# A change to a kernel

A Trainium2 kernel in raw Bass. Each change is traced through the code before it is run; then its result is given, and at the end why.

## The inputs

From the reference program:

~~~python
kernel_name = 'mk_seq_preln_d1_jaxref_r8_59ac3a'
~~~

The reference program's inputs, by name, type and shape:

~~~text
L0_attn_x: float32 [4, 1024, 128]
L0_attn_mask: bool [4, 256]
L0_attn_W_qk: float32 [128, 1024]
L0_attn_W_v: float32 [128, 128]
L0_attn_W_out: float32 [128, 128]
L0_attn_b_out: float32 [128]
L0_attn_conv: float32 [8, 21]
L0_ffn_ew: float32 [6, 3]
L0_ffn_act_w: float32 [6]
L0_ffn_We: float32 [20, 128, 128]
L0_ffn_be: float32 [20, 128]
L0_ffn_Wq: float32 [6, 128, 128]
L0_ffn_Wk: float32 [6, 128, 128]
L0_ffn_Wv: float32 [6, 128, 128]
L0_ffn_Wo: float32 [6, 128, 128]
L0_ffn_ln_g: float32 [128]
L0_ffn_ln_b: float32 [128]
~~~

## The kernel

This version passes the check below. Parts that the changes do not touch are left out, as marked.

~~~python
from contextlib import ExitStack
import numpy as np
import concourse.bass as bass
from concourse import mybir
F32 = mybir.dt.float32
F32R = mybir.dt.float32r
BF16 = mybir.dt.bfloat16
ACT = mybir.ActivationFunctionType
ALU = mybir.AluOpType
AX = mybir.AxisListType
P = 128
BATCH, TOK, DIM = 4, 1024, 128
HEADS, QUAD, DV = 8, 4, 16
SLOT = 32
CHUNK = 512
NCHUNK = TOK // CHUNK
KB = TOK // P
BPC = CHUNK // P
DQK = 64
MAXPOS = 10
NREL = 2 * MAXPOS + 1
SCALE_A = DQK ** -0.5
KROWS_A = 96
MROW_A = DQK
# ... lines 25 to 27 left out
NE = 512
HALF_STEPS = NCHUNK * KB
PIECES = QUAD * KB
NODES = 6
UNITS = NODES * BATCH
SCALE_B = DV ** -0.5
TERMS = ((0, 0), (0, 1), (1, 0), (1, 1), (0, 2), (2, 0))
MROW_B = DV * len(TERMS)
# ... lines 36 to 40 left out
D16 = 16
def edges():
    at, out = 0, []
# ... lines 44 to 66 left out
def program(nc, x, w_qk, w_v, w_out, b_out, conv, conv_rev, ew, act_w, We, be, Wq, Wk, Wv, Wo, ln_g, ln_b,
# ... lines 68 to 78 left out
    x_rows = x.rearrange("b (t p) d -> b p t d", p=P)
    out_rows = out.rearrange("b (t p) d -> b p t d", p=P)
    with ExitStack() as ctx:
        def psum(name, n):
            return ctx.enter_context(nc.psum_tensor(name, [P, n], F32))
        psM = [psum(f"ps_max{i}", TOK) for i in range(2)]
        psS = [psum(f"ps_score{i}", CHUNK) for i in range(2)]
        psO = psum("ps_ctx", CHUNK)
        psX = psum("ps_misc", CHUNK)
        sid = ctx.enter_context(nc.sbuf_tensor("ident_sb", [P, P], F32))
        stored = ctx.enter_context(nc.semaphore("node_stored"))
        with nc.sbuf_tensor("tab_scores", [P, 2, HEADS, WIN], F32) as tabS, \
                nc.sbuf_tensor("tab_maxima", [P, 2, HEADS, WIN], F32R) as tabM:
# ... lines 92 to 98 left out
    def sb(name, shape, dt=F32):
        return ctx.enter_context(nc.sbuf_tensor(name, shape, dt))
    def sem(name):
        return ctx.enter_context(nc.semaphore(name))
    return sb, sem
def prelude(nc, psM, psS, psX, sid, exchange, x_rows, conv, conv_rev, ew, act_w, We, be, Wq, Wk, Wv, Wo, ident,
            xnt, ext, wpd, wvd, wfd, tabS, tabM):
    EDGES = edges()
    with ExitStack() as ctx:
        sb, sem = allocators(nc, ctx)
# ... lines 109 to 134 left out
        w_in, wo_in, small_in, id_in = sem("w_in"), sem("wo_in"), sem("small_in"), sem("id_in")
# ... lines 136 to 145 left out
        with nc.Block() as block:
            @block.sync
            def _(sp):
# ... lines 149 to 176 left out
                for k in range(4):
                    first = NE // 2 - (P, MAXPOS)[k % 2] - (P - 1)
# ... lines 179 to 242 left out
            def _(dve):
# ... lines 244 to 256 left out
                for b in range(BATCH):
# ... lines 258 to 266 left out
                    nc.vector.tensor_scalar(mv[:, :, 1], mv[:, :, 1], EPS_X, None, ALU.add).then_inc(ve_ready, 1)
# ... lines 268 to 277 left out
                nc.vector.tensor_copy(bet[:], psX[:, 0:3 * NODES]).then_inc(be_copied, 1)
                dve.wait_ge(wo_in, 2 * QUAD * D16)
                for c in range(NODES):
# ... lines 281 to 286 left out
                    nc.vector.tensor_copy(wet[:], psM[1][:, 0:3 * P].rearrange("p (k n) -> p k n", k=3)).then_inc(wt_copied, 1)
# ... lines 288 to 291 left out
                    nc.vector.tensor_scalar(wvs[:, c], prod_ps[:, 2], s[2], None, ALU.mult).then_inc(wm_copied, 1)
# ... lines 293 to 296 left out
                    nc.vector.tensor_scalar(bcol[:, 0:1], psX[:, 34:35], s[2], None, ALU.mult).then_inc(wb_copied, 1)
# ... lines 298 to 303 left out
                    nc.vector.tensor_tensor(wfs[:, c, 3 * P:3 * P + 1], bsum[:, 0:1], bsum[:, 1:2],
                                            ALU.add).then_inc(wo_ready, 1)
                for n in range(4 * HEADS):
                    dve.wait_ge(tab_ready, n + 1)
                    dst = tabS[:, n // HEADS, n % HEADS] if n < 2 * HEADS else tabM[:, n // HEADS - 2, n % HEADS]
                    nc.vector.tensor_copy(dst, psS[n % 2][:, 0:WIN]).then_inc(tab_copied, 1)
                nc.vector.memset(bsum[:], 0.0).then_inc(w_done, 1)
def context_done(nc, dve, c32, den, inv, g, ring, o_copied, den_step, steady):
    copied, base = known(dve, g + 1), known(dve, 2 * g)
    dve.wait_ge(steady, 1)
    dve.wait_ge(o_copied, copied)
# ... lines 315 to 333 stand in the diff
        xnb = sb("xnb", [P, TOK])
        wqk = sb("wqk", [P, 2 * HEADS * DQK])
        wv = sb("wv_a", [P, P])
        wo = sb("wo_a", [P, 2, P])
        cb = sb("cb", [P, HEADS, NREL])
        cm = sb("cm", [P, HEADS, KB, NCHUNK])
# ... lines 340 to 353 stand in the diff
        sd = sb("sd_a", [P, BPC])
        rs = sb("rs_a", [P, BPC])
        xh = sb("xh", [P, BPC, DIM])
        nt = sb("nt", [P, CHUNK])
# ... lines 358 to 367 stand in the diff
        ve_ready, sd_ready, xh_ready = sem("a_ve_ready"), sem("a_sd_ready"), sem("a_xh_ready")
        stats_done, aggr_done, rs_done = sem("a_stats_done"), sem("a_aggr_done"), sem("a_rs_done")
# ... lines 370 to 381 stand in the diff
                sp.dma_start(xnb[:], xnt[0]).then_inc(xn_in, D16)
                sp.dma_start(wqk[:], w_qk).then_inc(w_in, D16)
                sp.dma_start(wv[:], w_v).then_inc(w_in, D16)
# ... lines 385 to 392 stand in the diff
                        h = QUAD * q + i
# ... lines 394 to 401 stand in the diff
                    sp.dma_start(x1d[one(f)].rearrange("o p t d -> (o p) t d"), x1[:]).then_inc(x1_out, D16)
                def node_store(b, c):
                    f = NCHUNK * b + c
                    sp.wait_ge(ft_copied, f + 1)
                    sp.dma_start(node[one(b), :, CHUNK * c:CHUNK * c + CHUNK].rearrange("o p n -> (o p) n"),
                                 nt[:]).then_inc(stored, D16)
# ... lines 408 to 415 stand in the diff
                        x1_store(b - 1, 1)
                    if not last:
                        sp.wait_ge(v_ready, 2 * b + 2)
                        sp.dma_start(xnb[:], xnt[one(b + 1)].rearrange("o p n -> (o p) n")).then_inc(xn_in, D16)
                    if not first:
                        node_store(b - 1, 1)
                    load_rows(b, 0)
                    maxima(2 * b + 1, 1)
                    x1_store(b, 0)
                    node_store(b, 0)
                    load_rows(b, 1)
                    if not last:
                        maxima(2 * b + 2, 0)
# ... lines 429 to 435 left out
                sp.wait_ge(x1_out, BATCH * NCHUNK * D16)
                sp.wait_ge(stored, BATCH * NCHUNK * D16)
            @block.tensor
            def _(pe):
                def project(hh, q, n):
# ... lines 441 to 448 stand in the diff
                        ins = pe.matmul(psX[:, 64 * kb:64 * kb + 64], xnb[:, P * kb:P * kb + P],
                                        wv[:, 64 * q:64 * q + 64], start=True, stop=True)
# ... lines 451 to 464 stand in the diff
                    ins.then_inc(mx_ready, 1)
                def turn_maxima(hh):
                    pe.wait_ge(mx_final, hh + 1)
                    pe.transpose(psX[0:PIECES, 0:P], mx[:], sid[:]).then_inc(mt_ready, 1)
# ... lines 469 to 481 stand in the diff
                    ins.then_inc(s_ready, 1)
                def contexts(hh, q, s):
                    kb, g = s % KB, NCHUNK * hh + s // KB
                    if s == 0:
                        pe.wait_ge(v_copied, hh + 1)
                    pe.wait_ge(exp_done, QUAD * (HALF_STEPS * hh + s + 1))
                    if kb == 0 and not (isinstance(g, int) and g == 0):
# ... lines 489 to 493 left out
                def output(b, c):
                    pe.wait_ge(cn_done, 2 * NCHUNK * b + NCHUNK + c + 1)
# ... lines 496 to 500 left out
                def turn_rows(b, c):
                    pe.wait_ge(xh_ready, NCHUNK * b + c + 1)
                    for t in range(BPC):
                        ins = pe.transpose(psX[:, P * t:P * t + P], xh[:, t], sid[:])
                    ins.then_inc(ft_ready, 1)
                def half(hh, b, q, first, last):
                    for s in range(HALF_STEPS):
                        scores(hh, q, s, 0)
                        scores(hh, q, s, 1)
                        if not last:
# ... lines 511 to 523 stand in the diff
                                    pe.wait_ge(ft_copied, NCHUNK * b + q)
                                else:
                                    pe.wait_ge(v_copied, hh + 2)
                                turn_maxima(hh + 1)
                        if s == FO[q] and not (first and q == 0):
                            if last:
                                pe.wait_ge(mt_copied, hh + 1)
                            else:
                                pe.wait_ge(v_copied, hh + 2)
                            output(b - 1 + q, 1 - q)
                        if s == FT[q] and not (first and q == 0):
                            pe.wait_ge(fo_copied, NCHUNK * b + q)
                            turn_rows(b - 1 + q, 1 - q)
# ... lines 537 to 555 stand in the diff
                pe.wait_ge(v_copied, 1)
                turn_maxima(0)
                half(0, 0, 0, True, False)
                half(1, 0, 1, True, False)
                with pe.Fori(1, BATCH - 1) as b:
                    half(2 * b, b, 0, False, False)
                    half(2 * b + 1, b, 1, False, False)
                half(2 * BATCH - 2, BATCH - 1, 0, False, False)
                half(2 * BATCH - 1, BATCH - 1, 1, False, True)
                contexts(2 * BATCH - 1, 1, HALF_STEPS - 1)
                pe.wait_ge(ft_copied, NCHUNK * BATCH - 1)
                output(BATCH - 1, 1)
                pe.wait_ge(fo_copied, NCHUNK * BATCH)
# ... lines 569 to 582 stand in the diff
                                   ACT.Identity).then_inc(v_copied, 1)
                def root(b, c):
                    act.wait_ge(ve_ready, NCHUNK * b + c + 1)
                    act.activation(sd[:], mv[:, :, 1], ACT.Sqrt).then_inc(sd_ready, 1)
                def turned(b, c):
# ... lines 588 to 591 left out
                    act.activation(nt[:], psX[:], ACT.Identity).then_inc(ft_copied, 1)
                def context_copy(g, ring):
                    act.wait_ge(pv_done, KB * (g + 1))
                    if not (isinstance(g, int) and g < 2):
                        act.wait_ge(cn_done, g - 1)
                    act.activation(c32[:, ring], psO[:], ACT.Identity).then_inc(o_copied, 1)
                def half(hh, b, q, first, last):
                    begin = first and q == 0
                    for s in range(HALF_STEPS):
                        if s % KB == 1 and not (begin and s == 1):
                            context_copy(NCHUNK * hh + s // KB - 1, (s // KB + 1) % 2)
                        if not (begin and s < 2):
                            act.wait_ge(pv_done, HALF_STEPS * hh + s - 1)
                        at = (0, NREL - 1)[side(s % KB, s // KB)[0]]
                        for i in range(QUAD):
                            n = QUAD * s + i
                            act.wait_ge(s_ready, QUAD * HALF_STEPS * hh + n + 1)
                            act.activation(pt[:, s % 2, i], psS[n % 2][:], ACT.Exp, scale=SCALE_A,
# ... lines 610 to 629 stand in the diff
                with act.Fori(1, BATCH - 1) as b:
                    half(2 * b, b, 0, False, False)
                    half(2 * b + 1, b, 1, False, False)
                half(2 * BATCH - 2, BATCH - 1, 0, False, False)
                half(2 * BATCH - 1, BATCH - 1, 1, False, True)
                context_copy(2 * NCHUNK * BATCH - 1, 1)
                root(BATCH - 1, 1)
# ... lines 637 to 648 stand in the diff
                        dve.wait_ge(mx_final, hh)
                    nc.vector.tensor_reduce(mx2[:, p], psM[p % 2][:].rearrange("p (c n) -> p c n", c=NCHUNK), AX.X,
                                            ALU.max).then_inc(mx_done, 1)
                def maxima_final(hh, q):
                    dve.wait_ge(mx_done, PIECES * (hh + 1))
                    nc.vector.tensor_tensor(mx3[:], mx2[:], cm[:, QUAD * q:QUAD * q + QUAD].rearrange(
                        "p i t c -> p (i t) c"), ALU.add).then_inc(mx_biased, 1)
                    dve.wait_ge(mx_biased, hh + 1)
                    if not (isinstance(hh, int) and hh == 0):
                        dve.wait_ge(mt_ready, hh)
                    nc.vector.tensor_reduce(mx[:], mx3[:], AX.X, ALU.max).then_inc(mx_final, 1)
# ... lines 660 to 677 stand in the diff
                    ins.then_inc(stats_done, 1)
                    dve.wait_ge(consts, 1)
                    dve.wait_ge(stats_done, f + 1)
                    for t in range(BPC):
# ... lines 682 to 684 left out
                    nc.vector.tensor_scalar(mv[:, :, 1], mv[:, :, 1], EPS_X, None, ALU.add).then_inc(ve_ready, 1)
                def rows_norm(b, c):
# ... lines 687 to 690 left out
                    for t in range(BPC):
                        ins = nc.vector.tensor_scalar(xh[:, t], x1[:, t], mv[:, t, 0:1], rs[:, t:t + 1],
                                                      ALU.subtract, ALU.mult)
                    ins.then_inc(xh_ready, 1)
                def half(hh, b, q, first, last):
                    begin = first and q == 0
                    for s in range(HALF_STEPS):
                        if not last:
# ... lines 699 to 706 stand in the diff
                                turned_maxima(hh + 1)
                        if s % KB == 1 and not (begin and s == 1):
# ... lines 709 to 730 stand in the diff
                    for c in range(NCHUNK):
                        ins = nc.vector.tensor_scalar(cm[:, :, t, c], cb[:, :, (NREL - 1, 0)[side(t, c)[0]]], 1.0 / SCALE_A, None,
# ... lines 733 to 739 stand in the diff
                turned_maxima(0)
                half(0, 0, 0, True, False)
                half(1, 0, 1, True, False)
                with dve.Fori(1, BATCH - 1) as b:
                    half(2 * b, b, 0, False, False)
                    half(2 * b + 1, b, 1, False, False)
# ... lines 746 to 752 stand in the diff
            def _(pool):
                def normalise(hh, q, c):
                    g = NCHUNK * hh + c
# ... lines 756 to 769 stand in the diff
    return slice(i, i + 1) if isinstance(i, int) else bass.ds(i, 1)
def graph(nc, psM, psS, psO, psX, sid, wpd, wvd, wfd, node, partd, stored):
    with ExitStack() as ctx:
        sb, sem = allocators(nc, ctx)
        qs = [sb(f"qs{i}", [KROWS_B, HEADS, TOK], BF16) for i in range(2)]
        ks = [sb(f"ks{i}", [P, HEADS, TOK], BF16) for i in range(2)]
        vs = [sb(f"vs{i}", [P, KB, HEADS, SLOT]) for i in range(2)]
        pt = sb("pt_b", [P, 2, QUAD, CHUNK])
        part = sb("part", [P, 2, 3, TOK], BF16)
        full = sb("full", [P, 2, TOK])
        rest = sb("rest", [P, CHUNK])
        xq, xk, xv, xf = sb("xq", [P, TOK]), sb("xk", [P, TOK]), sb("xv", [P, TOK]), sb("xf", [P, TOK])
        wp, wv, wf = sb("wp", [P, WP_COLS]), sb("wv_b", [P, P]), sb("wf", [P, WF_COLS])
# ... lines 783 to 789 stand in the diff
        ones = sem("b_ones")
        minus = sem("b_minus")
        p_in, v_in, f_in = sem("b_p_in"), sem("b_v_in"), sem("b_f_in")
        pj_ready, pj_copied, split_done, rest_done = (
# ... lines 794 to 797 left out
        mx_ready, mx_done = sem("b_mx_ready"), sem("b_mx_done")
        mt_ready, mt_copied, mp_step, mp_done = sem("b_mt_ready"), sem("b_mt_copied"), sem("b_mp_step"), sem("b_mp_done")
        mrow = [sem("b_mrow0"), sem("b_mrow1")]
        s_ready, exp_done, pv_done = sem("b_s_ready"), sem("b_exp_done"), sem("b_pv_done")
        o_copied, den_step, rec_ready, cn_done = sem("b_o_copied"), sem("b_den_step"), sem("b_rec_ready"), sem("b_cn_done")
        fin_ready, fin_copied = sem("b_fin_ready"), sem("b_fin_copied")
        PJ = 2 * NCHUNK
        NS = QUAD * UNIT_STEPS
        NM = 2 * PIECES
        NG = 2 * NCHUNK
# ... lines 808 to 810 left out
        V_STEP = {6: 0, 7: 1}
# ... lines 812 to 815 left out
        with nc.Block() as block:
            @block.sync
            def _(sp):
                def row(t, i):
# ... lines 820 to 822 left out
                def load_projection(w):
                    used, there = at(PJ * w), at(NCHUNK * D16 * (w + 1))
                    c, query_at = at(w // BATCH), at(w)
                    key_at = at(w % BATCH + w // (5 * BATCH) * BATCH)
                    if not is_first(w):
                        sp.wait_ge(pj_copied, used)
                    sp.wait_ge(stored, there)
                    sp.dma_start(wp[:], row(wpd, c)).then_inc(p_in, D16)
                    sp.dma_start(xq[:], row(node, query_at)).then_inc(p_in, D16)
                    sp.dma_start(xk[:], row(node, key_at)).then_inc(p_in, D16)
                def load_values(w):
                    used, there = at(2 * w), at(NCHUNK * D16 * (w + 1))
                    c, value_at = at(w // BATCH), at((w // BATCH + 1) // 2 * BATCH + w % BATCH)
                    if not is_first(w):
                        sp.wait_ge(v_ready, used)
                    sp.wait_ge(stored, there)
                    sp.dma_start(wv[:], row(wvd, c)).then_inc(v_in, D16)
                    sp.dma_start(xv[:], row(node, value_at)).then_inc(v_in, D16)
                def load_residual(u):
                    used, c, query_at = at(NCHUNK * u), at(u // BATCH), at(u)
                    if not is_first(u):
                        sp.wait_ge(fin_copied, used)
                    sp.dma_start(wf[:], row(wfd, c)).then_inc(f_in, D16)
# ... lines 846 to 860 left out
                def maxima_rows(w, par, q):
                    sp.wait_ge(mp_done, 2 * w + q + 1)
                    for k in range(3):
                        dst = qs[par][MROW_B + k:MROW_B + k + 1, QUAD * q:QUAD * q + QUAD, :]
# ... lines 865 to 909 left out
            def _(pe):
                def project(w, n):
                    qk, c = n // NCHUNK, n % NCHUNK
                    if n == 0:
                        pe.wait_ge(p_in, 3 * D16 * (w + 1))
                    pe.matmul(psX[:], wp[:, P * qk:P * qk + P], (xq, xk)[qk][:, CHUNK * c:CHUNK * c + CHUNK],
                              start=True, stop=True).then_inc(pj_ready, 1)
                def values(w, n):
                    if n == 0:
                        pe.wait_ge(v_in, 2 * D16 * (w + 1))
                    for t in range(BPC):
                        kb = BPC * n + t
# ... lines 922 to 924 left out
                def maxima(w, par, p):
                    h, qb = p // KB, p % KB
# ... lines 927 to 938 left out
                def scores(u, par, s, i):
# ... lines 940 to 944 left out
                    h, qc, kb = QUAD * (s // HALF_STEPS) + i, s // KB % NCHUNK, s % KB
# ... lines 946 to 948 left out
                def contexts(u, par, s):
                    kb, g = s % KB, s // KB
# ... lines 951 to 1045 left out
            def _(act):
                def project(w, n):
                    qk, c = n // NCHUNK, n % NCHUNK
                    cols = slice(CHUNK * c, CHUNK * c + CHUNK)
                    act.wait_ge(pj_ready, PJ * w + n + 1)
                    if n == 0 and not is_first(w):
                        act.wait_ge(stacked[1], STACK * w)
                    act.activation(full[:, qk, cols], psX[:], ACT.Identity, bias=wp[:, 2 * P + qk:2 * P + qk + 1])
                    act.activation(part[:, qk, 0, cols], psX[:], ACT.Identity,
                                   bias=wp[:, 2 * P + qk:2 * P + qk + 1]).then_inc(pj_copied, 1)
# ... lines 1056 to 1078 left out
                def unit(u, par, look):
                    for s in range(UNIT_STEPS):
# ... lines 1081 to 1087 left out
                        for i in range(QUAD):
                            n = QUAD * s + i
                            act.wait_ge(s_ready, NS * u + n + 1)
# ... lines 1091 to 1107 left out
                act.wait_ge(ones, 1)
# ... lines 1109 to 1123 left out
            def _(dve):
                def maxima(w, p):
                    dve.wait_ge(mx_ready, NM * w + p + 1)
                    if p % PIECES == 0 and not is_first(w):
                        dve.wait_ge(mt_ready, 2 * w - 1 + p // PIECES)
                    nc.vector.tensor_reduce(mx[:, p:p + 1], psM[p % 2][:], AX.X, ALU.max).then_inc(mx_done, 1)
                def unit(u, par, look):
                    for s in range(UNIT_STEPS):
                        if look >= 1:
                            for p in range(PER_STEP * s, PER_STEP * (s + 1)):
                                maxima(u + 1, p)
                        if s in GROUP_STEP and not (is_first(u) and s == 1):
                            g = GROUP_STEP[s] - 1
# ... lines 1137 to 1143 stand in the diff
                for i in range(2):
                    ins = nc.vector.memset(ks[i][MROW_B:P], -1.0)
                ins.then_inc(minus, 1)
# ... lines 1147 to 1149 left out
                with dve.Fori(0, PAIRS) as i:
                    unit(2 * i + 1, 1, 2)
                    unit(2 * i + 2, 0, 2)
                unit(UNITS - 3, 1, 2)
# ... lines 1154 to 1160 stand in the diff
                    qk, c = n // NCHUNK, n % NCHUNK
                    cols = slice(CHUNK * c, CHUNK * c + CHUNK)
                    pool.wait_ge(pj_copied, PJ * w + n + 1)
                    if not (is_first(w) and n == 0):
                        pool.wait_ge(split_done, PJ * w + n)
                    nc.gpsimd.tensor_tensor(part[:, qk, 1, cols], full[:, qk, cols], part[:, qk, 0, cols],
                                            ALU.subtract)
                    nc.gpsimd.tensor_tensor(rest[:], full[:, qk, cols], part[:, qk, 0, cols],
                                            ALU.subtract).then_inc(rest_done, 1)
                    pool.wait_ge(rest_done, PJ * w + n + 1)
                    nc.gpsimd.tensor_tensor(part[:, qk, 2, cols], rest[:], part[:, qk, 1, cols],
                                            ALU.subtract).then_inc(split_done, 1)
                def split_maxima(w, q):
                    pool.wait_ge(mt_copied, 2 * w + q + 1)
                    nc.gpsimd.tensor_tensor(mpart[:, 1], m32[:], mpart[:, 0], ALU.subtract)
                    nc.gpsimd.tensor_tensor(mrest[:], m32[:], mpart[:, 0], ALU.subtract).then_inc(mp_step, 1)
                    pool.wait_ge(mp_step, 2 * w + q + 1)
                    nc.gpsimd.tensor_tensor(mpart[:, 2], mrest[:], mpart[:, 1], ALU.subtract).then_inc(mp_done, 1)
                def normalise(u, g):
# ... lines 1180 to 1186 stand in the diff
                        normalise(u - 1, NG - 1)
                    split_maxima(u, 1)
                    if look >= 2:
                        split(u + 2, 0)
                    normalise(u, 0)
# ... lines 1192 to 1210 left out
def finish(nc, psM, sid, node, x1d, ln_g, ln_b, out_rows):
    with ExitStack() as ctx:
        sb, sem = allocators(nc, ctx)
        nin = sb("nin", [P, 2, TOK])
        x1 = sb("x1_c", [P, 2, KB, DIM])
# ... lines 1216 to 1228 left out
        with nc.Block() as block:
            @block.sync
            def _(sp):
                for k, w in enumerate((ln_g, ln_b)):
                    sp.dma_start(gb[:, k], w.rearrange("(o n) -> o n", o=1).to_broadcast([P, DIM])).then_inc(gb_in, D16)
                for b in range(BATCH):
                    if b >= 2:
                        sp.wait_ge(y_ready, b - 1)
                    sp.dma_start(nin[:, b % 2], node[UNITS + b]).then_inc(n_in[b % 2], D16)
                    for c in range(NCHUNK):
                        sp.dma_start(x1[:, b % 2, BPC * c:BPC * c + BPC], x1d[NCHUNK * b + c]).then_inc(x_in[b % 2], D16)
# ... lines 1240 to 1307 left out
~~~

## The check

Each version is built for the chip and then run in the instruction-level simulator with its race detector on. The run must end, and the outputs must be finite and agree with the reference within bounds. A version can fail by a data race, a semaphore race, a deadlock, NaN or inf, wrong values, a read of memory that it has not written, or a refusal by the build. The simulator fills memory that was never written with NaN and refuses most reads of bytes that still belong to an earlier tile. The race detector takes semaphore waits and drains, with what follows from them, as order. Queue order serves between TensorE's matmuls and transposes, except in the row-tile case below; on another engine it does not order a compute instruction's write after an earlier compute instruction's read, whatever the distance. It also counts as data races, when nothing orders them, two engines on one PSUM bank and 32-partition quadrant, reads included; two matmuls from different row tiles of one tiling mode into one bank and quadrant; and two Pool instructions in which different Q7 cores both read or both write the same 16 partitions, the cores being counted from each operand's start partition. A wait on an engine's compute instruction covers its earlier compute instructions. Most reads of SBUF or PSUM bytes last written under another tensor's name are refused, padding included.

## Change 1, to the kernel above

~~~diff
--- before.py
+++ after.py
@@ -315,19 +315,23 @@
     link = chain(dve, den_step, base)
     link(nc.vector.transpose(den[:], c32[:, ring]))
     nc.vector.reciprocal(inv[:], den[:].rearrange("p (k r) -> p k r", r=SLOT)[:, :, DV]).then_inc(den_step, 1)
-def context_inverse(nc, dve, rec, inv, g, ring, rec_ready, den_step, steady):
+def context_inverse(nc, dve, rec, inv, g, cn_done, rec_ready, den_step, steady):
     there = known(dve, 2 * g + 2)
+    if not (isinstance(g, int) and g == 0):
+        used = known(dve, g)
     dve.wait_ge(steady, 1)
     dve.wait_ge(den_step, there)
-    nc.vector.transpose(rec[:, ring], inv[:].unsqueeze(2).to_broadcast([P, CHUNK // SLOT, SLOT])).then_inc(rec_ready, 1)
+    if not (isinstance(g, int) and g == 0):
+        dve.wait_ge(cn_done, used)
+    nc.vector.transpose(rec[:], inv[:].unsqueeze(2).to_broadcast([P, CHUNK // SLOT, SLOT])).then_inc(rec_ready, 1)
 def first_attention(nc, psM, psS, psO, psX, sid, x_rows, w_qk, w_v, w_out, b_out, conv, xnt, x1d, node, tabS, tabM,
                     stored):
     with ExitStack() as ctx:
         sb, sem = allocators(nc, ctx)
-        q1 = [sb(f"q1_{q}", [KROWS_A, QUAD, TOK]) for q in range(2)]
-        k1 = [sb(f"k1_{q}", [KROWS_A, QUAD, TOK]) for q in range(2)]
-        qr = sb("qr", [KROWS_A, QUAD, TOK], F32R)
-        kr = sb("kr", [KROWS_A, QUAD, TOK], F32R)
+        khl = [sb(f"khl_{q}", [P, QUAD, TOK], F32R) for q in range(2)]
+        qhh = [sb(f"qhh_{q}", [P, QUAD, TOK], F32R) for q in range(2)]
+        qlm = [sb(f"qlm_{q}", [KROWS_A, QUAD, TOK], F32R) for q in range(2)]
+        khm = sb("khm", [KROWS_A, QUAD, TOK], F32R)
         vs = [sb(f"vs_{q}", [P, KB, QUAD, SLOT]) for q in range(2)]
         pt = sb("pt", [P, 2, QUAD, CHUNK])
         idr = sb("idr", [P, P], F32R)
@@ -340,14 +344,13 @@
         mx2 = sb("mx2", [P, PIECES, NCHUNK])
         mx3 = sb("mx3", [P, PIECES, NCHUNK])
         mx = sb("mx_a", [P, PIECES])
-        m32 = sb("m32_a", [PIECES, P])
+        mhl = sb("mhl", [PIECES, 2, P], F32R)
         c32 = sb("c32_a", [P, 2, CHUNK])
         den = sb("den_a", [P, CHUNK])
         inv = sb("inv_a", [P, CHUNK // SLOT])
-        rec = sb("rec_a", [P, 2, CHUNK])
+        rec = sb("rec_a", [P, CHUNK])
         cn = sb("cn_a", [P, 2, NCHUNK, CHUNK])
-        xr = sb("xr", [P, BPC, DIM])
-        bo = sb("bo", [P, BPC, DIM])
+        bo = sb("bo", [P, DIM])
         x1 = sb("x1", [P, BPC, DIM])
         stats = sb("stats_a", [P, BPC, 6])
         mv = sb("mv_a", [P, BPC, 2])
@@ -358,10 +361,11 @@
         w_in, zeroed, cb_in = sem("a_w_in"), sem("a_zeroed"), sem("a_cb_in")
         consts = sem("a_consts")
         xn_in, xr_in = sem("a_xn_in"), sem("a_xr_in")
-        pj_ready, pj_copied, r_done = sem("a_pj_ready"), sem("a_pj_copied"), sem("a_r_done")
+        pj_ready, pj_high, pj_low, q_twice, k_again = (
+            sem("a_pj_ready"), sem("a_pj_high"), sem("a_pj_low"), sem("a_q_twice"), sem("a_k_again"))
         v_ready, v_copied = sem("a_v_ready"), sem("a_v_copied")
         mx_ready, mx_done, mx_biased, mx_final = sem("a_mx_ready"), sem("a_mx_done"), sem("a_mx_biased"), sem("a_mx_final")
-        mt_ready, mt_copied, mrow = sem("a_mt_ready"), sem("a_mt_copied"), sem("a_mrow")
+        mt_ready, mt_high, mt_copied, mrow = sem("a_mt_ready"), sem("a_mt_high"), sem("a_mt_copied"), sem("a_mrow")
         s_ready, exp_done, pv_done = sem("a_s_ready"), sem("a_exp_done"), sem("a_pv_done")
         o_copied, den_step, rec_ready, cn_done = sem("a_o_copied"), sem("a_den_step"), sem("a_rec_ready"), sem("a_cn_done")
         fo_ready, fo_copied, x1_ready, x1_out = sem("a_fo_ready"), sem("a_fo_copied"), sem("a_x1_ready"), sem("a_x1_out")
@@ -370,12 +374,16 @@
         ft_ready, ft_copied = sem("a_ft_ready"), sem("a_ft_copied")
         PJ = 8
         PJ_ORDER = [(qk, j, c) for j in range(2) for qk in range(2) for c in range(NCHUNK)]
-        V_STEP, MT_STEP, FIRST_M, M_PER = 4, 14, 3, 3
+        TWICE_STEP = {2: 0, 3: 1, 5: 4, 6: 5}
+        Q_PJ = [n for n in range(PJ) if not PJ_ORDER[n][0]]
+        V_STEP, MT_STEP, FIRST_M, M_STEPS = 4, 14, 4, 10
         FO = {0: 5, 1: 10}
         FT = {0: 8, 1: 13}
         def pieces_at(s):
-            lo = max(0, (s - FIRST_M) * M_PER)
-            return range(min(lo, PIECES), min(max(0, (s - FIRST_M + 1) * M_PER), PIECES))
+            first, last = (min(max(0, n), M_STEPS) for n in (s - FIRST_M, s - FIRST_M + 1))
+            return range(PIECES * first // M_STEPS, PIECES * last // M_STEPS)
+        def pj_bank(n):
+            return psM[n % 4 // 2][:, CHUNK * (n % 2):CHUNK * (n % 2) + CHUNK]
         with nc.Block() as block:
             @block.sync
             def _(sp):
@@ -385,8 +393,7 @@
                 sp.dma_start(cb[:].rearrange("p h r -> p (h r)"),
                              conv.rearrange("h r -> (h r)").rearrange("(o n) -> o n", o=1)
                              .to_broadcast([P, HEADS * NREL])).then_inc(cb_in, D16)
-                for t in range(BPC):
-                    sp.dma_start(bo[:, t], b_out.rearrange("(o n) -> o n", o=1).to_broadcast([P, DIM])).then_inc(w_in, D16)
+                sp.dma_start(bo[:], b_out.rearrange("(o n) -> o n", o=1).to_broadcast([P, DIM])).then_inc(w_in, D16)
                 sp.wait_ge(zeroed, 1)
                 for q in range(2):
                     for i in range(QUAD):
@@ -394,8 +401,9 @@
                         sp.dma_start(wo[SLOT * i:SLOT * i + DV, q], w_out[h * DV:(h + 1) * DV, :]).then_inc(w_in, D16)
                 def maxima(hh, q):
                     sp.wait_ge(mt_copied, hh + 1)
-                    sp.dma_start(q1[q][MROW_A:MROW_A + 1, :, :].rearrange("o i (t n) -> o (i t) n", t=KB),
-                                 m32[:]).then_inc(mrow, D16)
+                    for k in range(2):
+                        row = qlm[q][MROW_A + k:MROW_A + k + 1, :, :].bitcast(F32)
+                        sp.dma_start(row.rearrange("o i (t n) -> o (i t) n", t=KB), mhl[:, k].bitcast(F32)).then_inc(mrow, D16)
                 def x1_store(b, c):
                     f = NCHUNK * b + c
                     sp.wait_ge(x1_ready, f + 1)
@@ -408,8 +416,8 @@
                 def load_rows(b, c):
                     f = NCHUNK * b + c
                     if not (isinstance(f, int) and f == 0):
-                        sp.wait_ge(fo_copied, f)
-                    sp.dma_start(xr[:], x_rows[one(b), :, BPC * c:BPC * c + BPC].rearrange("o p t d -> (o p) t d")
+                        sp.wait_ge(x1_out, f * D16)
+                    sp.dma_start(x1[:], x_rows[one(b), :, BPC * c:BPC * c + BPC].rearrange("o p t d -> (o p) t d")
                                  ).then_inc(xr_in, D16)
                 def batch(b, first, last):
                     if not first:
@@ -441,8 +449,12 @@
                     qk, j, c = PJ_ORDER[n]
                     if q == 0 and n == 0:
                         pe.wait_ge(xn_in, (hh // 2 + 1) * D16)
+                    if n >= 4:
+                        pe.wait_ge(pj_low, PJ * hh + n - 3)
+                    elif n == 0 and not (isinstance(hh, int) and hh == 0):
+                        pe.wait_ge(mx_done, PIECES * hh)
                     col = qk * HEADS * DQK + (QUAD * q + 2 * j) * DQK
-                    pe.matmul(psX[:], wqk[:, col:col + P], xnb[:, CHUNK * c:CHUNK * c + CHUNK],
+                    pe.matmul(pj_bank(n), wqk[:, col:col + P], xnb[:, CHUNK * c:CHUNK * c + CHUNK],
                               start=True, stop=True).then_inc(pj_ready, 1)
                 def values(hh, q):
                     for kb in range(KB):
@@ -451,14 +463,16 @@
                     ins.then_inc(v_ready, 1)
                 def maxima(hh, q, p):
                     i, qb = p // KB, p % KB
+                    if p < 2:
+                        pe.wait_ge(pj_low, PJ * hh + PJ - 2 + 2 * p)
                     if p % (2 * KB) == 0:
-                        pe.wait_ge(r_done, PJ * hh + 4 * (p // (2 * KB) + 1))
+                        pe.wait_ge(q_twice, 4 * hh + 2 * (p // (2 * KB) + 1))
                     if not (isinstance(hh, int) and hh == 0 and p < 2):
                         pe.wait_ge(mx_done, PIECES * hh + p - 1)
                     for kc in range(NCHUNK):
                         s, lo, hi, at = side(qb, kc)
-                        ins = pe.matmul(psM[p % 2][:, CHUNK * kc:CHUNK * kc + CHUNK], qr[:, i, P * qb:P * qb + P],
-                                        kr[:, i, CHUNK * kc:CHUNK * kc + CHUNK], start=True, stop=hi == 0)
+                        ins = pe.matmul(psM[p % 2][:, CHUNK * kc:CHUNK * kc + CHUNK], qhh[q][:, i, P * qb:P * qb + P],
+                                        khl[q][:, i, CHUNK * kc:CHUNK * kc + CHUNK], start=True, stop=hi == 0)
                         if hi:
                             ins = pe.matmul(psM[p % 2][:, CHUNK * kc + lo:CHUNK * kc + hi], idr[:],
                                             tabM[:, s, QUAD * q + i, at:at + hi - lo], start=False, stop=True)
@@ -469,13 +483,17 @@
                 def scores(hh, q, s, i):
                     n = QUAD * s + i
                     if n == 0:
-                        pe.wait_ge(mrow, (hh + 1) * D16)
+                        pe.wait_ge(mrow, 2 * (hh + 1) * D16)
                     if not (isinstance(hh, int) and hh == 0 and n < 2):
                         pe.wait_ge(exp_done, QUAD * HALF_STEPS * hh + n - 1)
                     kb, qc = s % KB, s // KB
+                    if s < KB and i == 0:
+                        pe.wait_ge(k_again, KB * hh + kb + 1)
                     sd_, lo, hi, at = side(kb, qc)
-                    ins = pe.matmul(psS[n % 2][:], k1[q][:, i, P * kb:P * kb + P],
-                                    q1[q][:, i, CHUNK * qc:CHUNK * qc + CHUNK], start=True, stop=hi == 0)
+                    pe.matmul(psS[n % 2][:], khl[q][:, i, P * kb:P * kb + P],
+                              qhh[q][:, i, CHUNK * qc:CHUNK * qc + CHUNK], start=True, stop=False)
+                    ins = pe.matmul(psS[n % 2][:], khm[:, i, P * kb:P * kb + P],
+                                    qlm[q][:, i, CHUNK * qc:CHUNK * qc + CHUNK], start=False, stop=hi == 0)
                     if hi:
                         ins = pe.matmul(psS[n % 2][:, lo:hi], sid[:], tabS[:, sd_, QUAD * q + i, at:at + hi - lo],
                                         start=False, stop=True)
@@ -511,13 +529,9 @@
                             for p in pieces_at(s):
                                 maxima(hh + 1, 1 - q, p)
                             if s < PJ // 2:
-                                if s:
-                                    pe.wait_ge(pj_copied, PJ * (hh + 1) + 2 * s)
-                                else:
-                                    pe.wait_ge(mt_copied, hh + 1)
                                 project(hh + 1, 1 - q, 2 * s)
                             if s == V_STEP:
-                                pe.wait_ge(pj_copied, PJ * (hh + 2))
+                                pe.wait_ge(mt_copied, hh + 1)
                                 values(hh + 1, 1 - q)
                             if s == MT_STEP:
                                 if not (first and q == 0):
@@ -537,19 +551,15 @@
                         scores(hh, q, s, 2)
                         scores(hh, q, s, 3)
                         if not last and s < PJ // 2:
-                            pe.wait_ge(pj_copied, PJ * (hh + 1) + 2 * s + 1)
                             project(hh + 1, 1 - q, 2 * s + 1)
                         if s:
                             contexts(hh, q, s - 1)
                         elif not (first and q == 0):
                             contexts(hh - 1, 1 - q, HALF_STEPS - 1)
-                pe.wait_ge(w_in, (2 + BPC + 2 * QUAD) * D16)
+                pe.wait_ge(w_in, (3 + 2 * QUAD) * D16)
                 pe.wait_ge(consts, 1)
                 for n in range(PJ):
-                    if n:
-                        pe.wait_ge(pj_copied, n)
                     project(0, 0, n)
-                pe.wait_ge(pj_copied, PJ)
                 values(0, 0)
                 for p in range(PIECES):
                     maxima(0, 0, p)
@@ -569,14 +579,19 @@
                 turn_rows(BATCH - 1, 1)
             @block.scalar
             def _(act):
-                def project(hh, q, n):
+                def high(hh, q, n):
                     qk, j, c = PJ_ORDER[n]
                     act.wait_ge(pj_ready, PJ * hh + n + 1)
-                    dst = (q1, k1)[qk][q]
                     for k in range(2):
-                        ins = act.activation(dst[0:DQK, 2 * j + k, CHUNK * c:CHUNK * c + CHUNK],
-                                             psX[DQK * k:DQK * k + DQK, :], ACT.Identity)
-                    ins.then_inc(pj_copied, 1)
+                        ins = act.activation((qhh, khl)[qk][q][0:DQK, 2 * j + k, CHUNK * c:CHUNK * c + CHUNK],
+                                             pj_bank(n)[DQK * k:DQK * k + DQK, :], ACT.Identity)
+                    ins.then_inc(pj_high, 1)
+                def twice(hh, q, n):
+                    j, c = PJ_ORDER[n][1:]
+                    heads, cols = slice(2 * j, 2 * j + 2), slice(CHUNK * c, CHUNK * c + CHUNK)
+                    act.wait_ge(pj_high, PJ * hh + n + 1)
+                    act.activation(qhh[q][DQK:P, heads, cols], qhh[q][0:DQK, heads, cols].bitcast(F32),
+                                   ACT.Identity).then_inc(q_twice, 1)
                 def values(hh, q):
                     act.wait_ge(v_ready, hh + 1)
                     act.activation(vs[q][:, :, :, 0:DV], psX[:].rearrange("p (k i d) -> p k i d", k=KB, i=QUAD),
@@ -610,20 +625,22 @@
                                            bias=cb[:, QUAD * q + i, at:at + 1]
                                            ).then_inc(exp_done, 1)
                             if i == 1:
-                                if not last and s < PJ // 2:
-                                    project(hh + 1, 1 - q, 2 * s)
                                 if not last and s == V_STEP:
                                     values(hh + 1, 1 - q)
                                 if s == FO[q] + 1 and not begin:
                                     root(b - 1 + q, 1 - q)
                                 if s == FT[q] and not begin:
                                     turned(b - 1 + q, 1 - q)
-                            if i == 3 and not last and s < PJ // 2:
-                                project(hh + 1, 1 - q, 2 * s + 1)
+                            if i == 0 and not last and s in TWICE_STEP:
+                                twice(hh + 1, 1 - q, TWICE_STEP[s])
+                            if i >= 2 and not last and s < PJ // 2:
+                                high(hh + 1, 1 - q, 2 * s + i - 2)
                 act.wait_ge(cb_in, D16)
                 act.wait_ge(consts, 1)
                 for n in range(PJ):
-                    project(0, 0, n)
+                    high(0, 0, n)
+                for n in Q_PJ:
+                    twice(0, 0, n)
                 values(0, 0)
                 half(0, 0, 0, True, False)
                 half(1, 0, 1, True, False)
@@ -637,12 +654,16 @@
                 turned(BATCH - 1, 1)
             @block.vector
             def _(dve):
-                def rounded(hh, q, n):
+                def low(hh, q, n):
                     qk, j, c = PJ_ORDER[n]
-                    dve.wait_ge(pj_copied, PJ * hh + n + 1)
-                    nc.vector.tensor_copy((qr, kr)[qk][0:DQK, 2 * j:2 * j + 2, CHUNK * c:CHUNK * c + CHUNK],
-                                          (q1, k1)[qk][q][0:DQK, 2 * j:2 * j + 2, CHUNK * c:CHUNK * c + CHUNK]
-                                          ).then_inc(r_done, 1)
+                    cols = slice(CHUNK * c, CHUNK * c + CHUNK)
+                    dst = (qlm[q][0:DQK], khl[q][DQK:P])[qk]
+                    dve.wait_ge(pj_high, PJ * hh + n + 1)
+                    for k in range(2):
+                        ins = nc.vector.tensor_tensor(dst[:, 2 * j + k, cols], pj_bank(n)[DQK * k:DQK * k + DQK, :],
+                                                      (qhh, khl)[qk][q][0:DQK, 2 * j + k, cols].bitcast(F32),
+                                                      ALU.subtract)
+                    ins.then_inc(pj_low, 1)
                 def maxima(hh, p):
                     dve.wait_ge(mx_ready, PIECES * hh + p + 1)
                     if p == 0 and not (isinstance(hh, int) and hh == 0):
@@ -660,18 +681,19 @@
                 def turned_maxima(hh):
                     dve.wait_ge(mt_ready, hh + 1)
                     if not (isinstance(hh, int) and hh == 0):
-                        dve.wait_ge(mrow, hh * D16)
-                    nc.vector.tensor_copy(m32[:], psX[0:PIECES, 0:P]).then_inc(mt_copied, 1)
+                        dve.wait_ge(mrow, 2 * hh * D16)
+                    nc.vector.tensor_copy(mhl[:, 0], psX[0:PIECES, 0:P]).then_inc(mt_high, 1)
+                    dve.wait_ge(mt_high, hh + 1)
+                    nc.vector.tensor_tensor(mhl[:, 1], psX[0:PIECES, 0:P], mhl[:, 0].bitcast(F32),
+                                            ALU.subtract).then_inc(mt_copied, 1)
                 def rows_out(b, c):
                     f = NCHUNK * b + c
                     dve.wait_ge(fo_ready, f + 1)
                     dve.wait_ge(xr_in, (f + 1) * D16)
-                    if not (isinstance(f, int) and f == 0):
-                        dve.wait_ge(x1_out, f * D16)
-                    nc.vector.tensor_tensor(x1[:], psX[:].rearrange("p (t d) -> p t d", t=BPC), xr[:],
+                    nc.vector.tensor_tensor(x1[:], psX[:].rearrange("p (t d) -> p t d", t=BPC), x1[:],
                                             ALU.add).then_inc(fo_copied, 1)
                     dve.wait_ge(fo_copied, f + 1)
-                    nc.vector.tensor_tensor(x1[:], x1[:], bo[:], ALU.add).then_inc(x1_ready, 1)
+                    nc.vector.tensor_tensor(x1[:], x1[:], bo[:].unsqueeze(1).to_broadcast([P, BPC, DIM]), ALU.add).then_inc(x1_ready, 1)
                     dve.wait_ge(x1_ready, f + 1)
                     for t in range(BPC):
                         ins = nc.vector.bn_stats(stats[:, t], x1[:, t])
@@ -699,8 +721,8 @@
                             for p in pieces_at(s):
                                 maxima(hh + 1, p)
                             if s < PJ // 2:
-                                rounded(hh + 1, 1 - q, 2 * s)
-                                rounded(hh + 1, 1 - q, 2 * s + 1)
+                                low(hh + 1, 1 - q, 2 * s)
+                                low(hh + 1, 1 - q, 2 * s + 1)
                             if s == MT_STEP - 1:
                                 maxima_final(hh + 1, 1 - q)
                             if s == MT_STEP:
@@ -709,22 +731,19 @@
                             context_done(nc, dve, c32, den, inv, NCHUNK * hh + s // KB - 1, (s // KB + 1) % 2,
                                          o_copied, den_step, consts)
                         if s % KB == 2 and not (begin and s == 2):
-                            context_inverse(nc, dve, rec, inv, NCHUNK * hh + s // KB - 1, (s // KB + 1) % 2,
+                            context_inverse(nc, dve, rec, inv, NCHUNK * hh + s // KB - 1, cn_done,
                                             rec_ready, den_step, consts)
                         if s == FO[q] and not begin:
                             rows_out(b - 1 + q, 1 - q)
                         if s == FT[q] - 1 and not begin:
                             rows_norm(b - 1 + q, 1 - q)
                 for q in range(2):
-                    nc.vector.memset(q1[q][DQK:KROWS_A], 0.0)
-                    nc.vector.memset(k1[q][DQK:KROWS_A], 0.0)
+                    nc.vector.memset(qlm[q][DQK:KROWS_A].bitcast(F32), 0.0)
                     nc.vector.memset(vs[q][:], 1.0)
-                nc.vector.memset(qr[DQK:KROWS_A].bitcast(F32), 0.0)
-                nc.vector.memset(kr[DQK:KROWS_A].bitcast(F32), 0.0)
+                nc.vector.memset(khm[DQK:KROWS_A].bitcast(F32), 0.0)
                 nc.vector.memset(wo[:], 0.0).then_inc(zeroed, 1)
                 dve.wait_ge(zeroed, 1)
-                for q in range(2):
-                    nc.vector.memset(k1[q][MROW_A:MROW_A + 1], -1.0)
+                nc.vector.memset(khm[MROW_A:MROW_A + 2].bitcast(F32), -1.0)
                 nc.vector.tensor_copy(idr[:], sid[:])
                 dve.wait_ge(cb_in, D16)
                 for t in range(KB):
@@ -733,7 +752,7 @@
                                                       ALU.mult)
                 ins.then_inc(consts, 1)
                 for n in range(PJ):
-                    rounded(0, 0, n)
+                    low(0, 0, n)
                 for p in range(PIECES):
                     maxima(0, p)
                 maxima_final(0, 0)
@@ -746,7 +765,7 @@
                 half(2 * BATCH - 2, BATCH - 1, 0, False, False)
                 half(2 * BATCH - 1, BATCH - 1, 1, False, True)
                 context_done(nc, dve, c32, den, inv, 2 * NCHUNK * BATCH - 1, 1, o_copied, den_step, consts)
-                context_inverse(nc, dve, rec, inv, 2 * NCHUNK * BATCH - 1, 1, rec_ready, den_step, consts)
+                context_inverse(nc, dve, rec, inv, 2 * NCHUNK * BATCH - 1, cn_done, rec_ready, den_step, consts)
                 rows_out(BATCH - 1, 1)
                 rows_norm(BATCH - 1, 1)
             @block.gpsimd
@@ -756,14 +775,38 @@
                     pool.wait_ge(rec_ready, g + 1)
                     if not (isinstance(hh, int) and hh < 2):
                         pool.wait_ge(fo_ready, hh - q - NCHUNK + c + 1)
-                    nc.gpsimd.tensor_tensor(cn[:, q, c], c32[:, c], rec[:, c], ALU.mult).then_inc(cn_done, 1)
-                def batch(b):
-                    for q in range(2):
-                        for c in range(NCHUNK):
-                            normalise(2 * b + q, q, c)
-                batch(0)
-                with pool.Fori(1, BATCH) as b:
-                    batch(b)
+                    nc.gpsimd.tensor_tensor(cn[:, q, c], c32[:, c], rec[:], ALU.mult).then_inc(cn_done, 1)
+                def again(hh, q, kb):
+                    start = isinstance(hh, int) and hh == 0
+                    if start and kb == 0:
+                        pool.wait_ge(pj_high, PJ)
+                    if not start:
+                        used = known(pool, QUAD * (HALF_STEPS * (hh - 1) + KB + kb + 1))
+                        pool.wait_ge(consts, 1)
+                        pool.wait_ge(s_ready, used)
+                    cols = slice(P * kb, P * kb + P)
+                    nc.gpsimd.tensor_scalar(khm[0:DQK, :, cols], khl[q][0:DQK, :, cols].bitcast(F32), 0.0, None, ALU.add
+                                            ).then_inc(k_again, 1)
+                def half(hh, q, first, last):
+                    if not (first and q == 0):
+                        normalise(hh - 1, 1 - q, 1)
+                    if not last:
+                        for kb in range(2):
+                            again(hh + 1, 1 - q, kb)
+                    normalise(hh, q, 0)
+                    if not last:
+                        for kb in range(2, KB):
+                            again(hh + 1, 1 - q, kb)
+                for kb in range(KB):
+                    again(0, 0, kb)
+                half(0, 0, True, False)
+                half(1, 1, True, False)
+                with pool.Fori(1, BATCH - 1) as b:
+                    half(2 * b, 0, False, False)
+                    half(2 * b + 1, 1, False, False)
+                half(2 * BATCH - 2, 0, False, False)
+                half(2 * BATCH - 1, 1, False, True)
+                normalise(2 * BATCH - 1, 1, 1)
 def known(eng, value):
     return value if isinstance(value, int) else eng.snap(eng.to_reg(value))
 def one(i):
@@ -783,7 +826,7 @@
         mx = sb("mx_b", [P, 2 * PIECES])
         m32, mrest = sb("m32_b", [PIECES, P]), sb("mrest", [PIECES, P])
         mpart = sb("mpart", [PIECES, 3, P], BF16)
-        c32, rec = sb("c32_b", [P, 2, CHUNK]), sb("rec_b", [P, 2, CHUNK])
+        c32, rec = sb("c32_b", [P, 2, CHUNK]), sb("rec_b", [P, CHUNK])
         den, inv = sb("den_b", [P, CHUNK]), sb("inv_b", [P, CHUNK // SLOT])
         cn = sb("cn_b", [P, 2, NCHUNK, CHUNK])
         nt = sb("nt_b", [P, NCHUNK, CHUNK])
@@ -1137,7 +1180,7 @@
                             context_done(nc, dve, c32, den, inv, NG * u + g, g % 2, o_copied, den_step, ones)
                         if s - 1 in GROUP_STEP and not (is_first(u) and s == 2):
                             g = GROUP_STEP[s - 1] - 1
-                            context_inverse(nc, dve, rec, inv, NG * u + g, g % 2, rec_ready, den_step, ones)
+                            context_inverse(nc, dve, rec, inv, NG * u + g, cn_done, rec_ready, den_step, ones)
                 for i in range(2):
                     ins = nc.vector.memset(vs[i][:], 1.0)
                 ins.then_inc(ones, 1)
@@ -1154,7 +1197,7 @@
                 unit(UNITS - 2, 0, 1)
                 unit(UNITS - 1, 1, 0)
                 context_done(nc, dve, c32, den, inv, NG * UNITS - 1, 1, o_copied, den_step, ones)
-                context_inverse(nc, dve, rec, inv, NG * UNITS - 1, 1, rec_ready, den_step, ones)
+                context_inverse(nc, dve, rec, inv, NG * UNITS - 1, cn_done, rec_ready, den_step, ones)
             @block.gpsimd
             def _(pool):
                 def split(w, n):
@@ -1180,7 +1223,7 @@
                     pool.wait_ge(rec_ready, NG * u + g + 1)
                     if not is_first(u):
                         pool.wait_ge(fin_ready, NCHUNK * (u - 1) + g % 2 + 1)
-                    nc.gpsimd.tensor_tensor(cn[:, g // 2, g % 2], c32[:, g % 2], rec[:, g % 2],
+                    nc.gpsimd.tensor_tensor(cn[:, g // 2, g % 2], c32[:, g % 2], rec[:],
                                             ALU.mult).then_inc(cn_done, 1)
                 def unit(u, look):
                     if not is_first(u):
~~~

### Trace

1. Hunks in order.
   - `context_inverse` gains a `cn_done` wait and one `rec` buffer.
   - The attention operands become `khl`, `qhh`, `qlm`, `khm`. `m32` becomes `mhl`, `xr` goes, and `bo` and `rec` shrink.
   - Semaphores change to `pj_high`, `pj_low`, `q_twice`, `k_again`, `mt_high`. Piece steps change, and `pj_bank` is added in `psM`.
   - SP sends two maxima rows and loads rows into `x1`.
   - PE projects into `psM`, and scores take two F32R matmuls.
   - ACT gets `high` and `twice`. DVE gets `low`, a split `turned_maxima` and in-place `rows_out`. Pool gets `again` and a new order.
   - `graph` uses the single `rec`.

2. Space. The limit is close, so bytes per partition are summed.
   - Seven 16384-byte operands give 114688. `vs` 8192 and `pt` 16384 bring 139264.
   - `idr`, `xnb`, `wqk`, `wv`, `wo`, `cb`, `cm` bring 150688. `mx2`, `mx3`, `mx`, `mhl` bring 152352.
   - `c32`, `den`, `inv`, `rec`, `cn` bring 168800. `bo`, `x1`, small tiles, `xh`, `nt`, `sid` bring 176128.
   - `WIN` is left out. A width of P+P+MAXPOS = 266 would make the two tables 34048, total 210176. The Trainium skill's SBUF page leaves about 208 KiB after the DMA scratch. That fits by about 2,600 bytes, but rests on an inferred width.

3. Projection banks: can a bank be reused too early?
   - `pj_bank(n)` gives n=0,1 the two banks of `psM[0]`, n=2,3 those of `psM[1]`, and n=4 returns to n=0's bank.
   - Project 4 waits `pj_low` >= 8hh+1, so low 0 is done, and low 0 waited for high 0. Both readers are past.
   - Project 0 of hh>0 waits `mx_done` >= 32hh, so every earlier reduction is done.
   - Maxima p=0 waits `pj_low` >= 8hh+6, which covers n=4,5 of `psM[0]`; p=1 waits 8hh+8. ACT and DVE never share a bank, since low n waits high n.

4. Data for maxima. `PJ_ORDER` is Q0,Q0,K0,K0,Q1,Q1,K1,K1, so `Q_PJ` = 0,1,4,5.
   - p=0 needs two `twice` calls (ACT steps 2 and 3); p=16 needs four (steps 5 and 6). `pieces_at` runs 0..2 at s=4, 16..18 at s=9 and 28..31 at s=13, then is empty. All 32 pieces are covered before `maxima_final` at s=13.
   - `twice` at s=2 asks for high 0, done at s=0.

5. Could step order hang on the projections?
   - At s=2, project 4 wants low 0 and project 5 wants low 1, both in DVE step 0. At s=3 they want lows 2 and 3, from DVE step 1, ahead of that step's `context_done`.
   - ACT runs high 2s after exp i=2 and high 2s+1 after i=3. PE issues project 2s before scores 2 and 2s+1 after scores 3. There is no cycle.

6. Overwriting `qhh`, `khl` and `qlm` for hh+1 while half hh-1 still reads them? `high` waits `pj_ready` of a project that PE issues in half hh, after all scores of hh-1. PE had waited there on `k_again` and `q_twice`, so Pool's reads and ACT's own `twice` reads are also ordered. `low` and `twice` follow `pj_high`.

7. `again` on Pool has no `pj_high` wait when hh>0. Is `khl` written?
   - For the next half, kb=0 waits `s_ready` through step 8 of the current half. Score n=35 there waited `exp_done` for n=33, an ACT instruction of step 8, after all eight highs of steps 0..3. The order follows.
   - The same count, `QUAD * (HALF_STEPS * (hh - 1) + KB + kb + 1)`, ends exactly with step 8+kb, the last reader of that `khm` block.
   - The following half waits `k_again` >= 8hh+kb+1 at s<8, and later steps inherit it.

8. Initial contents.
   - `khl` and `qhh` have both 64-row halves written by `high`, `low` and `twice`. `qlm` and `khm` have rows 64..95 zeroed. `khm[64:66]` becomes -1 after the `zeroed` wait. PE waits `consts`. The DMA fills `qlm` rows 64 and 65.
   - The products are khi·qhi + klo·qhi + khi·qlo − mhi − mlo. The missing klo·qlo is second order. The maximum lacks the qlo term, but the same shift divides out of numerator and denominator.

9. Operand rules.
   - `low` reads one PSUM and one SBUF tensor, so the VectorE page's different-quadrant hazard, for two SBUF inputs, does not arise; one PSUM input is allowed.
   - `again` stays in SBUF, as GpSimd must, with equal partitions 0..63 on both sides.
   - DMA rows are bitcast to F32 on both sides, so no cast is asked of an SP queue; the DMA page says a float32r destination would cast.
   - The 96-row and 128-row operands both start at partition 0.

10. Maxima rows. `turned_maxima` waits `mrow` >= 32hh before rewriting `mhl`, and waits `mt_high` before reading its first half. PE waits 32(hh+1), both DMAs. The next pair is issued only after `mt_copied`, itself behind that DVE wait.

11. `psX` without projections. `values` at s=4 waits `mt_copied` >= hh+1, the second read of the previous transpose. `output` waits `v_copied`, or `mt_copied` in the last half, or `ft_copied` after it. No gap opens.

12. `x1` as a load target: can the DMA overwrite rows that `rows_norm` still reads? `x1_out` alone covers only the store. In SP order `load_rows(b, 0)` follows `node_store(b - 1, 1)`, and `load_rows(b, 1)` follows `node_store(b, 0)`. Each waits `ft_copied`, which follows `turn_rows`, `xh_ready` and therefore `rows_norm`. `w_in` now totals 3+8 DMAs, matching the PE wait; DVE reads `bo` after `fo_ready`.

13. Single `rec`: is there a cycle?
   - DVE at s=2 of half hh, g=2hh-1, waits `cn_done` >= 2hh-1, that is normalise(hh-1, chunk 0). Pool places it after two `again` calls needing step 9 of half hh-1, and its `rec_ready` came at s=10.
   - At s=10 of half hh, g=2hh, DVE waits for normalise(hh-1, chunk 1), Pool's first entry in that half, fed at s=2.
   - `output` for q=1 at s=10 needs normalise(hh,0). The scores of step 9 are already issued, and DVE's inverse precedes `rows_out`. Nothing loops.
   - At b=1 the moved normalise(2b-1) waits `fo_ready` >= 0, harmless.

14. `inv` in the last half, where no maxima run: reciprocal g=14 at s=9 overwrites what inverse 13 read at s=2. `link` goes by `chain(dve, den_step, base)`; its body is left out. With the reciprocal behind a wait for the new transpose's `den_step`, that wait covers the earlier DVE read.

15. `graph` waits on normalise(g-1) too. Pool's unit begins with normalise(u-1, NG-1), then splits, then normalise(u, 0). Its remaining order and `GROUP_STEP` are left out, so a hang there cannot be excluded, though nothing printed points to one.

16. Weighing. No fault follows from the printed lines. The riskiest new access is the row DMA into `x1`, closed by `sp.wait_ge(ft_copied, f + 1)` in the `node_store` before it. The remaining doubts are the tight space total and the hidden graph schedule. The forecast is a pass.

Verdict before the run: it passes the check (chance of passing: 82 in 100).

### Result

The version passed the check.

## Why change 1 passed

A near version failed with a data race:

~~~text
RaceCondition: Serialization hazard (Pool instruction with Q7 core 4 writing SBUF partitions 64-79 then Pool instruction with Q7 core 0 writing SBUF partitions 64-79): the earlier instruction is Pool instruction #25 and engine Pool is only synchronized with Pool instructions through #23 when the current instruction issues; two Q7 cores both reading, or both writing, the same 16 SBUF partitions at the same time can corrupt data and hang the Pool engine (seen on trn2 hardware). Make the Pool engine wait for the earlier instruction's completion before it issues the current one.
Earlier instruction:
[cut]
~~~

From that version to this one (the hunks that bear on the fault; 4 others are left out):

~~~diff
--- before.py
+++ after.py
@@ -586,4 +587,10 @@
                                              pj_bank(n)[DQK * k:DQK * k + DQK, :], ACT.Identity)
                     ins.then_inc(pj_high, 1)
+                def twice(hh, q, n):
+                    j, c = PJ_ORDER[n][1:]
+                    heads, cols = slice(2 * j, 2 * j + 2), slice(CHUNK * c, CHUNK * c + CHUNK)
+                    act.wait_ge(pj_high, PJ * hh + n + 1)
+                    act.activation(qhh[q][DQK:P, heads, cols], qhh[q][0:DQK, heads, cols].bitcast(F32),
+                                   ACT.Identity).then_inc(q_twice, 1)
                 def values(hh, q):
                     act.wait_ge(v_ready, hh + 1)
@@ -766,10 +777,4 @@
                         pool.wait_ge(fo_ready, hh - q - NCHUNK + c + 1)
                     nc.gpsimd.tensor_tensor(cn[:, q, c], c32[:, c], rec[:], ALU.mult).then_inc(cn_done, 1)
-                def twice(hh, q, n):
-                    j, c = PJ_ORDER[n][1:]
-                    heads, cols = slice(2 * j, 2 * j + 2), slice(CHUNK * c, CHUNK * c + CHUNK)
-                    pool.wait_ge(pj_high, PJ * hh + n + 1)
-                    nc.gpsimd.tensor_scalar(qhh[q][DQK:P, heads, cols], qhh[q][0:DQK, heads, cols].bitcast(F32), 0.0, None,
-                                            ALU.add).then_inc(q_twice, 1)
                 def again(hh, q, kb):
                     start = isinstance(hh, int) and hh == 0
@@ -784,12 +789,7 @@
                                             ).then_inc(k_again, 1)
                 def half(hh, q, first, last):
-                    if not last:
-                        for n in Q_PJ[:2]:
-                            twice(hh + 1, 1 - q, n)
                     if not (first and q == 0):
                         normalise(hh - 1, 1 - q, 1)
                     if not last:
-                        for n in Q_PJ[2:]:
-                            twice(hh + 1, 1 - q, n)
                         for kb in range(2):
                             again(hh + 1, 1 - q, kb)
~~~

The easiest place to break was Pool. The check's rule, repeated by the message, forbids two Pool instructions in which different Q7 cores both read, or both write, the same 16 partitions with no completion wait between, cores counting from each operand's start partition.

In the near version `twice` ran as `nc.gpsimd.tensor_scalar(qhh[q][DQK:P, heads, cols], ...)`. Its output starts at partition 64, so core 0 writes 64-79. A Pool write that starts at 0 and spans 128 partitions, such as `cn[:, q, c]` in `normalise`, puts core 4 there. The message names just that: core 4, then core 0, with Pool synchronized only through #23 while the earlier write is #25. The tensors need not be the same. The message's pair is cut, so `normalise` followed by `twice` is likely; the removed `half` placed `twice` directly behind a `normalise`.

This version moves the copy to ScalarE: `act.activation(qhh[q][DQK:P, heads, cols], ...)`. The attention's remaining Pool operands, in `again` (`khm[0:DQK...]`, `khl[q][0:DQK...]`) and `normalise`, all start at 0, so each core keeps its own 16 partitions. The GPSIMD page agrees that consecutive Pool instructions are no barrier between cores.

On a chip. No chip run of this version is shown, and a pass in the simulator leaves that open.

The trace in hindsight. Step 9 came nearest: `again` has "equal partitions 0..63 on both sides". It did not map Q7 cores from start partitions, or compare `again` with `normalise`, so the closing fact was only half stated; step 16 named the `x1` load as riskiest instead. Step 2's table width was inferred, and the build settles that it fits. Step 14 leaned on the left-out body of `chain`, and step 15 on the left-out graph order; the run shows no race or hang there in the simulator.

To carry over. When a copy to another partition range moves onto or off Pool, list each Pool operand's start partition and count Q7 cores from it; a write that starts at 64 beside a 128-partition write from 0 needs a completion wait or an explicit drain between them.
